# Completion semaphores for the output stores of the last layer's row groups, one per staging buffer

A Trainium2 kernel in raw Bass, reviewed for correctness before it was run.

## The reference

~~~python
import numpy as np
import jax
import jax.numpy as jnp
def _softmax(x, axis=-1):
    return jax.nn.softmax(x, axis=axis)
def _gelu(x):
    return jax.nn.gelu(x, approximate=True)
def _silu(x):
    return jax.nn.silu(x)
def _sigmoid(x):
    return jax.nn.sigmoid(x)
def _layernorm(x, axis=-1, eps=1e-05):
    m = jnp.mean(x, axis=axis, keepdims=True)
    v = jnp.var(x, axis=axis, keepdims=True)
    return (x - m) / jnp.sqrt(v + eps)
def _scatter_add(tgt, idx, src, axis=0):
    return tgt.at[idx].add(src)
def _segment_sum(src, seg, n):
    return jax.ops.segment_sum(src, seg, n)
kernel_name = 'mk_adj_ffn_d2_adj_r2_b4b8c9'
def setup_inputs(seed: int=0):
    np.random.seed(seed)
    _w = jnp.asarray
    def _rec_inputs():
        import jax
        import jax.numpy as jnp
        _gk = jax.random.key(seed)
        x = -0.0002928 + 1 * jax.random.normal(jax.random.fold_in(_gk, 1), (4096, 256), jnp.float32)
        _w = (1.0 + jnp.arange(4096, dtype=jnp.float32)) ** (-0.5)
        _w = _w / _w.mean()
        _pij = jnp.clip(0.00195312 * _w[:, None] * _w[None, :], 0.0, 1.0)
        _a = jax.random.uniform(jax.random.fold_in(_gk, 2), (4096, 4096)) < _pij
        _a = jnp.logical_or(_a, jnp.eye(4096, dtype=bool))
        _af = _a.astype(jnp.float32)
        adj = _af
        return (x, adj)
    x, adj = _rec_inputs()
    def _L0_gnn_setup():
        import jax, jax.numpy as jnp
        import numpy as np
        N = 4096
        F_IN = 256
        F_OUT = 256
        DENSITY = 0.01
        key = jax.random.key(seed)
        k_x, k_adj, k_w, k_b = jax.random.split(key, 4)
        input_features = jax.random.normal(k_x, (N, F_IN), dtype=jnp.float32)
        adj = (jax.random.uniform(k_adj, (N, N)) < DENSITY).astype(jnp.float32)
        idx = jnp.arange(N)
        adj = adj.at[idx, idx].set(1.0)
        W = jax.random.normal(k_w, (F_IN, F_OUT), dtype=jnp.float32) / np.sqrt(F_IN)
        b = jax.random.normal(k_b, (F_OUT,), dtype=jnp.float32) * 0.01
        return {'input_features': input_features, 'adj': adj, 'W': W, 'b': b}
    _L0_gnn_all = _L0_gnn_setup()
    _L0_gnn_in = {k: v for k, v in _L0_gnn_all.items() if k in ('W', 'b')}
    del _L0_gnn_all
    def _L0_ffn_setup():
        import jax, jax.numpy as jnp
        import numpy as np
        D_MODEL, D_FF, N_EXPERTS, TOP_K = (256, 1024, 8, 2)
        key = jax.random.key(seed)
        ks = jax.random.split(key, 7)
        B, S = (2, 1024)
        x = jax.random.normal(ks[0], (B, S, D_MODEL), dtype=jnp.float32)
        s1 = 1.0 / np.sqrt(D_MODEL)
        s2 = 1.0 / np.sqrt(D_FF)
        Wg = jax.random.normal(ks[1], (D_MODEL, N_EXPERTS), dtype=jnp.float32) * s1
        bg = jnp.zeros((N_EXPERTS,), dtype=jnp.float32)
        W1 = jax.random.normal(ks[2], (N_EXPERTS, D_MODEL, D_FF), dtype=jnp.float32) * s1
        b1 = jax.random.normal(ks[3], (N_EXPERTS, D_FF), dtype=jnp.float32) * s1
        W2 = jax.random.normal(ks[4], (N_EXPERTS, D_FF, D_MODEL), dtype=jnp.float32) * s2
        b2 = jax.random.normal(ks[5], (N_EXPERTS, D_MODEL), dtype=jnp.float32) * s2
        return {'x': x, 'Wg': Wg, 'bg': bg, 'W1': W1, 'b1': b1, 'W2': W2, 'b2': b2}
    _L0_ffn_all = _L0_ffn_setup()
    _L0_ffn_in = {k: v for k, v in _L0_ffn_all.items() if k in ('Wg', 'bg', 'W1', 'b1', 'W2', 'b2')}
    del _L0_ffn_all
    def _L1_gnn_setup():
        import jax, jax.numpy as jnp
        import numpy as np
        AVG_DEG = 32
        key = jax.random.key(seed)
        k1, k2, k3 = jax.random.split(key, 3)
        N, D_IN, D_OUT = (4096, 256, 256)
        x = jax.random.normal(k1, (N, D_IN), dtype=jnp.float32)
        u = jax.random.uniform(k2, (N, N), dtype=jnp.float32)
        A = (u < AVG_DEG / (2.0 * N)).astype(jnp.float32)
        A = A + A.T
        A = jnp.clip(A, 0.0, 1.0) * (1.0 - jnp.eye(N, dtype=jnp.float32))
        W = jax.random.normal(k3, (D_OUT, D_IN), dtype=jnp.float32) * (1.0 / np.sqrt(D_IN))
        b = jnp.zeros((D_OUT,), dtype=jnp.float32)
        return {'x': x, 'A': A, 'W': W, 'b': b}
    _L1_gnn_all = _L1_gnn_setup()
    _L1_gnn_in = {k: v for k, v in _L1_gnn_all.items() if k in ('W', 'b')}
    del _L1_gnn_all
    def _L1_ffn_setup():
        import jax, jax.numpy as jnp
        import numpy as np
        MARK_AX = 0
        OPCODE_BASE = 16
        OP_SHL = OPCODE_BASE + 23
        OP_SHR = OPCODE_BASE + 24
        ALU_LO = 64
        ALU_HI = 80
        AX_CARRY_LO = 96
        OUTPUT_LO = 128
        OUTPUT_HI = 144
        B, SEQ, D = (8, 16384, 256)
        key = jax.random.key(seed)
        ks = jax.random.split(key, 6)
        x = jax.random.uniform(ks[0], (B, SEQ, D), dtype=jnp.float32) * 0.4
        mark = (jax.random.uniform(ks[1], (B, SEQ)) < 0.75).astype(jnp.float32)
        op_sel = jax.random.randint(ks[2], (B, SEQ), 0, 3)
        lo = jax.random.randint(ks[3], (B, SEQ), 0, 16)
        hi = jax.random.randint(ks[4], (B, SEQ), 0, 16)
        sa = jax.random.randint(ks[5], (B, SEQ), 0, 16)
        oh = lambda idx: jax.nn.one_hot(idx, 16, dtype=jnp.float32)
        x = x.at[..., MARK_AX].set(mark)
        x = x.at[..., OP_SHL].set((op_sel == 1).astype(jnp.float32))
        x = x.at[..., OP_SHR].set((op_sel == 2).astype(jnp.float32))
        x = x.at[..., ALU_LO:ALU_LO + 16].set(oh(lo))
        x = x.at[..., ALU_HI:ALU_HI + 16].set(oh(hi))
        x = x.at[..., AX_CARRY_LO:AX_CARRY_LO + 16].set(oh(sa))
        return {'x_bd': x}
    _L1_ffn_all = _L1_ffn_setup()
    _L1_ffn_in = {k: v for k, v in _L1_ffn_all.items() if k in ()}
    del _L1_ffn_all
    return {'x': x, 'adj': adj, 'L0_gnn_W': _L0_gnn_in['W'], 'L0_gnn_b': _L0_gnn_in['b'], 'L0_ffn_Wg': _L0_ffn_in['Wg'], 'L0_ffn_bg': _L0_ffn_in['bg'], 'L0_ffn_W1': _L0_ffn_in['W1'], 'L0_ffn_b1': _L0_ffn_in['b1'], 'L0_ffn_W2': _L0_ffn_in['W2'], 'L0_ffn_b2': _L0_ffn_in['b2'], 'L1_gnn_W': _L1_gnn_in['W'], 'L1_gnn_b': _L1_gnn_in['b']}
def reference(x, adj, L0_gnn_W, L0_gnn_b, L0_ffn_Wg, L0_ffn_bg, L0_ffn_W1, L0_ffn_b1, L0_ffn_W2, L0_ffn_b2, L1_gnn_W, L1_gnn_b):
    import jax
    import jax.numpy as jnp
    def _L0_gnn_ref(input_features, adj, W, b):
        import jax, jax.numpy as jnp
        import numpy as np
        N = 4096
        F_IN = 256
        F_OUT = 256
        DENSITY = 0.01
        A = (adj != 0).astype(input_features.dtype)
        hidden = input_features @ W + b
        deg = jnp.sum(A, axis=0)
        return A @ hidden / deg[:, None]
    def _L0_ffn_ref(x, Wg, bg, W1, b1, W2, b2):
        import jax, jax.numpy as jnp
        import numpy as np
        D_MODEL, D_FF, N_EXPERTS, TOP_K = (256, 1024, 8, 2)
        B, S, D = x.shape
        xt = x.reshape(B * S, D)
        gate_logits = xt @ Wg + bg
        gate_scores = jax.nn.softmax(gate_logits, axis=-1)
        topk_scores, topk_idx = jax.lax.top_k(gate_scores, TOP_K)
        topk_scores = topk_scores / jnp.sum(topk_scores, axis=-1, keepdims=True)
        combine = jnp.sum(jax.nn.one_hot(topk_idx, N_EXPERTS, dtype=xt.dtype) * topk_scores[..., None], axis=1)
        h = jax.nn.gelu(jnp.einsum('td,edf->etf', xt, W1) + b1[:, None, :], approximate=False)
        expert_out = jnp.einsum('etf,efd->etd', h, W2) + b2[:, None, :]
        out = jnp.einsum('te,etd->td', combine, expert_out)
        return out.reshape(B, S, D)
    def _L1_gnn_ref(x, A, W, b):
        import jax, jax.numpy as jnp
        import numpy as np
        AVG_DEG = 32
        N = A.shape[0]
        A_t = A + jnp.eye(N, dtype=A.dtype)
        deg = jnp.sum(A_t, axis=1)
        d_inv_sqrt = jnp.where(deg > 0, jax.lax.rsqrt(deg), 0.0)
        adj_norm = A_t * d_inv_sqrt[:, None] * d_inv_sqrt[None, :]
        h = adj_norm @ x
        out = h @ W.T + b
        return jax.nn.relu(out)
    def _L1_ffn_ref(x_bd):
        import jax, jax.numpy as jnp
        import numpy as np
        MARK_AX = 0
        OPCODE_BASE = 16
        OP_SHL = OPCODE_BASE + 23
        OP_SHR = OPCODE_BASE + 24
        ALU_LO = 64
        ALU_HI = 80
        AX_CARRY_LO = 96
        OUTPUT_LO = 128
        OUTPUT_HI = 144
        B, SEQ, D = (8, 16384, 256)
        hot = x_bd > 0.5
        first16 = lambda off: jnp.argmax(hot[..., off:off + 16], axis=-1).astype(jnp.int32)
        lo = first16(ALU_LO)
        hi = first16(ALU_HI)
        sa = first16(AX_CARRY_LO)
        val = lo + 16 * hi
        shl = jnp.left_shift(val, sa) & 255
        shr = jnp.right_shift(val, sa)
        mark = hot[..., MARK_AX]
        is_shl = hot[..., OP_SHL]
        is_shr = jnp.logical_and(hot[..., OP_SHR], jnp.logical_not(is_shl))
        act_shl = jnp.logical_and(mark, is_shl)
        act_shr = jnp.logical_and(mark, is_shr)
        active = jnp.logical_or(act_shl, act_shr)
        res = jnp.where(act_shl, shl, jnp.where(act_shr, shr, 0))
        res = jnp.clip(res, 0, 255)
        rlo = res & 15
        rhi = res >> 4
        amp = 2.0 * active.astype(x_bd.dtype)
        add_lo = amp[..., None] * jax.nn.one_hot(rlo, 16, dtype=x_bd.dtype)
        add_hi = amp[..., None] * jax.nn.one_hot(rhi, 16, dtype=x_bd.dtype)
        out = x_bd.at[..., OUTPUT_LO:OUTPUT_LO + 16].add(add_lo)
        out = out.at[..., OUTPUT_HI:OUTPUT_HI + 16].add(add_hi)
        return out
    x = x + _L0_gnn_ref(_layernorm(x, axis=-1), adj, L0_gnn_W, L0_gnn_b)
    x = x + _L0_ffn_ref(_layernorm(x, axis=-1)[None], L0_ffn_Wg, L0_ffn_bg, L0_ffn_W1, L0_ffn_b1, L0_ffn_W2, L0_ffn_b2)[0]
    x = x + _L1_gnn_ref(_layernorm(x, axis=-1), adj, L1_gnn_W, L1_gnn_b)
    x = x + _L1_ffn_ref(_layernorm(x, axis=-1)[None])[0]
    return x
_drawn_inputs = setup_inputs
def setup_inputs(seed=0):
    import zlib
    import numpy as np
    out = dict(_drawn_inputs(seed))
    spreads = {'L0_ffn_bg': (0.0, 0.1), 'L1_gnn_b': (0.0, 0.1)}
    factors = {}
    for name, (base, spread) in spreads.items():
        noise = np.random.default_rng([zlib.crc32(name.encode()), seed]).standard_normal(out[name].shape)
        drawn = base * np.exp(spread * noise) if base else spread * noise
        out[name] = jnp.asarray(drawn.astype(out[name].dtype))
    for name, factor in factors.items():
        out[name] = (out[name] * factor).astype(out[name].dtype)
    return out
~~~

## The kernel before

This version failed with a semaphore race:

~~~text
SemaphoreRace: Activation (I-9182) waits for semaphore $233 out_stored >= 16, which can be met by Pool (I-8019) (incremented it to 16) and also by Pool (I-8053) (incremented it to 32): on hardware the wait may pass after either.
~~~

Parts that the change does not touch are left out, as marked.

~~~python
import concourse.bass as bass
from concourse import mybir
P = 128
T = 4096
NT = T // P
D = 256
DC = D // P
F = 1024
FC = F // P
E = 8
G = 8
NG = NT // G
SWEEP = 1024
NS = T // SWEEP
OT = SWEEP // P
RING = 8
NJG = NT // RING
RING2 = 16
EARLY = 4
HALF_SWEEP = 512
IB = SWEEP // HALF_SWEEP
SLOT = 256
SR = SLOT // P
MAX_SLOTS = (2 * T + E * (SLOT - 1)) // SLOT
MAX_PAIRS = (MAX_SLOTS + 1) // 2
BLOCKS = 2 * MAX_PAIRS * SR
WS = 64.0
YS = 256.0
EPS = 1e-5
# ... lines 30 to 33 left out
ALU = mybir.AluOpType
ACT = mybir.ActivationFunctionType
AX = mybir.AxisListType.X
ds = bass.ds
UNITS = 2 * E * DC
W2_UNIT0 = E * DC
LATE_UNIT0 = 28
LATE_ROWS_UNIT = 24
MIDDLE_RING = 4
PSUM_HOTS = 40
MORE_PAIRS = 2 * MAX_PAIRS
ROW = D + E
HOTS = 8
FLAG = 1.875
SUM_SCALE = 0.25
# ... lines 49 to 61 left out
def program(nc, x, adjT, W0, b0, Wg, bg, W1, b1t, W2, b2, WL, bL, identity, upper, out):
    ln_rows = nc.dram_tensor("ln_rows", [T + P, ROW], F32, kind="Internal").ap()
    x_rows = nc.dram_tensor("x_rows", [T + P, D], F32, kind="Internal").ap()
    end = nc.sbuf_usable_end - 32
    bottom = -(-nc.sbuf_base // 64) * 64
    X_AT = (end - NT * D * 4) // 64 * 64
    W_AT = X_AT + NT * D * 4 - UNITS * 2 * 1024 * 2
# ... lines 69 to 121 left out
    WORK_AT = keep.at
# ... lines 123 to 126 left out
    AFTER_AGG = work.at
    HALF_UNIT = 512
# ... lines 129 to 133 left out
    LATE_AT = W_AT - 16384
    adj_early = [Region(LATE_AT + k * 4096, W_AT)(f"adj_early{k}", [P, SWEEP], F32) for k in range(EARLY)]
    W2_u = W2.rearrange("e (h f p) d -> (e h) p f d", p=P, f=FC // 2)
    pb = [nc.alloc_psum_tensor(f"bank{i}", [P, 512], F32) for i in range(8)]
    sems = {}
    def sem(name):
        if name not in sems:
            sems[name] = nc.alloc_semaphore(name)
# ... lines 142 to 167 left out
    SUM_AT = w.at
    sum_hi = w("sum_hi", [P, DC, SWEEP], F16)
    sum_lo = w("sum_lo", [P, DC, SWEEP], F16)
    SUMS_END = w.at
# ... lines 172 to 174 left out
    SHARED_AT = w.at
# ... lines 176 to 238 left out
    LAST = D - 1
    BIG = 3.0e38
    UNIT_AT = {}
# ... lines 242 to 259 left out
    XT_FROM, ROWS_OUT_AT, ROWS_OUT_LAST = 14, 4, 20
    PIECES = ((0, 2), (2, 6), (8, 8), (16, 8), (24, 8))
# ... lines 262 to 931 left out
    FQ = FC // 2
    AHEAD = 4
# ... lines 934 to 937 left out
    UH = 1024 // D
# ... lines 939 to 1042 left out
                pe.wait_ge(sem("w2_parts"), e * 2 + 2)
                for q in range(FQ):
                    pe.wait_ge(sem("act_h_ready"), s * FQ + q + 1 + FQ)
                    for k in range(2):
                        f = 2 * q + k
                        for ah, wh in ((0, 0), (0, 1), (1, 0)):
                            for r in range(SR):
                                last = pe.matmul(pb[6 + r][:, 0:D], act_h[i][:, ah, f, r * P:(r + 1) * P],
                                                 experts[:, ds(e * DC + (W2_UNIT0 + f // UH), 1), wh,
                                                         (f % UH) * D:(f % UH + 1) * D].rearrange("p a n -> p (a n)"),
                                                 start=(f == 0 and (ah, wh) == (0, 0)), stop=(f == FC - 1 and ah == 1))
                last.then_inc(sem("y_ps_ready"), 1)
            pe.wait_ge(sem("rows_loaded0"), 16 * SR)
            transposes(0)
            first_layer(0, 0)
            next_transposes(1, 1, 1)
            with pe.Fori(0, more) as pr:
                first_layer(pr * 2 + 1, 1)
                next_transposes(pr * 2 + 2, 0, pr + 2)
                second_layer(pr * 2, 0)
                first_layer(pr * 2 + 2, 0)
                next_transposes(pr * 2 + 3, 1, pr + 2)
                second_layer(pr * 2 + 1, 1)
            first_layer(more * 2 + 1, 1)
            second_layer(more * 2, 0)
            second_layer(more * 2 + 1, 1)
        @block.scalar
        def _(a):
            a.sem_inc(sem("act_f_ready"), FQ)
            a.activation(warm[:, :], std[:, :], ACT.Gelu)
            more = a.value_load(table[0:1, MORE_PAIRS:MORE_PAIRS + 1], min_val=T // SLOT - 1, max_val=MAX_PAIRS - 1)
            with a.Fori(0, more + 1) as pr:
                for i in range(2):
                    s = pr * 2 + i
                    e = a.value_load(table[0:1, ds(s, 1)], min_val=0, max_val=E - 1)
                    for q in range(FQ):
                        a.wait_ge(sem("act_ps_ready"), s * FQ + q + 1)
                        a.wait_ge(sem("act_h_ready"), s * FQ + q + 1)
                        for k in range(2):
                            last = a.activation(act_f[q][:, k, :], pb[2 + q][:, k * SLOT:(k + 1) * SLOT], ACT.Gelu,
                                                bias=b1_sb[:, ds(e * FC + (2 * q + k), 1)], scale=1.0 / WS)
                        last.then_inc(sem("act_f_ready"), 1)
        @block.vector
        def _(v):
            v.sem_inc(sem("rT_ready"), 1)
            v.sem_inc(sem("act_h_ready"), FQ)
            v.sem_inc(sem("y_taken"), 2)
            v.sem_inc(sem("y_scaled"), SR)
            more = v.value_load(table[0:1, MORE_PAIRS:MORE_PAIRS + 1], min_val=T // SLOT - 1, max_val=MAX_PAIRS - 1)
            def take_rows(i):
                v.tensor_copy(rT[i][:, :, :, :].rearrange("p h c n -> p (h c n)"), pb[i][:, :].bitcast(F16)
                              ).then_inc(sem("rT_ready"), 1)
            def split_hidden(s, i):
                v.wait_ge(sem("y_ps_ready"), s + 1)
                for q in range(FQ):
                    v.wait_ge(sem("act_f_ready"), s * FQ + q + 1 + FQ)
                    hi = act_h[i][:, 0, 2 * q:2 * q + 2, :]
                    v.tensor_copy(hi, act_f[q][:, :, :]).then_inc(sem("act_hi_ready"), 1)
                    v.wait_ge(sem("act_hi_ready"), s * FQ + q + 1)
                    v.tensor_tensor(act_h[i][:, 1, 2 * q:2 * q + 2, :], act_f[q][:, :, :], hi, ALU.subtract
                                    ).then_inc(sem("act_h_ready"), 1)
            def next_rows(s, i):
                e = v.value_load(table[0:1, ds(s, 1)], min_val=0, max_val=E - 1)
                v.wait_ge(sem("rT_ps_ready"), s + 1 + 1)
                take_rows(i)
                v.tensor_copy(gates[:, ds(s * SR, SR)], row_gates[i][:, :, ds(e, 1)].rearrange("p r a -> p (r a)")
                              ).then_inc(sem("gates_taken"), 1)
            def split_late(k):
                v.wait_ge(sem("late_hi"), k + 1)
                v.scalar_tensor_tensor(out=experts[:, LATE_UNIT0 + k, 1, :], in0=late_stage[k][:, :], scalar=WS,
                                       in1=experts[:, LATE_UNIT0 + k, 0, :], op0=ALU.mult, op1=ALU.subtract
                                       ).then_inc(sem("w2_parts"), 1)
            def take_y(s, i):
                e = v.value_load(table[0:1, ds(s, 1)], min_val=0, max_val=E - 1)
                v.wait_ge(sem("y_ps_ready"), s + 1 + 2)
                v.wait_ge(sem("y_scaled"), s * SR + SR)
                v.wait_ge(sem("gates_taken"), s + 1)
                for r in range(SR):
                    last = v.scalar_tensor_tensor(out=y_f[:, r, :], in0=pb[6 + r][:, 0:D], scalar=1.0 / WS,
                                                  in1=b2_all[:, ds(e, 1), :].rearrange("p a d -> p (a d)"),
                                                  op0=ALU.mult, op1=ALU.add)
                last.then_inc(sem("y_taken"), 1)
                v.wait_ge(sem("y_taken"), s + 1 + 2)
                v.wait_ge(sem("y_free"), s + 1)
                for r in range(SR):
                    v.tensor_scalar(y[i][:, r, :], y_f[:, r, :], gates[:, ds(s * SR + r, 1)], None, ALU.mult
                                    ).then_inc(sem("y_scaled"), 1)
            v.sem_inc(sem("w2_parts"), LATE_UNIT0 - W2_UNIT0)
            for k in range(UNITS - LATE_UNIT0):
                split_late(k)
            next_rows(0, 0)
            split_hidden(0, 0)
            next_rows(1, 1)
            v.wait_ge(sem("b2_loaded"), 16)
            with v.Fori(0, more) as pr:
                for k in range(2):
                    s = pr * 2 + (k + 1)
                    split_hidden(s, (k + 1) % 2)
                    next_rows(s + 1, k)
                    take_y(s - 1, k)
            split_hidden(more * 2 + 1, 1)
            take_y(more * 2, 0)
            take_y(more * 2 + 1, 1)
    w = Region(WORK_AT, LATE_AT)
    feat = w("feat", [P, NT, 2, D], F16)
    agg_hi = w("agg_hi", [P, DC, SWEEP], F16)
    agg_lo = w("agg_lo", [P, DC, SWEEP], F16)
    w = Region(W_AT, X_AT)
    adj_g = adj_early + [w(f"adj_g{b}", [P, SWEEP], F32) for b in range(EARLY, RING2)]
    adj_1 = [flags_of(adj_g[b][:, :]) for b in range(RING2)]
    scale = w("scale", [P, G], F32)
    scaled = w("scaled", [P, 2, D], F32)
    grow = w("grow", [P, P], F32)
    dinv_y = w("dinv_y", [P, NT], F32)
    cnt = w("cnt", [P, NT], F32)
    root_in = w("root_in", [P, NT], F32)
    root = w("root", [P, NT], F32)
    square = w("square", [P, NT], F32)
    proj = w("proj", [P, 2, D], F32)
    made = [w(f"made{i}", [P, G, D], F32) for i in range(2)]
    factor = w("factor", [P, G], F32)
    shift = w("shift", [P, G], F32)
    LOOKED = 112
    z = w("z", [P, G, LOOKED], F32)
    rank = w("rank", [P, 3 * 16], F32)
    step16_i = w("step16_i", [P, 16], I32)
    step16 = w("step16", [P, 16], F32)
    hot = w("hot", [P, G, 3 * 16], F32)
    top = w("top", [P, G, 3], F32)
    idx = w("idx", [P, G, 3], F32)
    idx_i = w("idx_i", [P, G, 3], I32)
    val = w("val", [P, G], F32)
    val_i = w("val_i", [P, G], I32)
    sh_i = w("sh_i", [P, 2, G], I32)
    sh_f = w("sh_f", [P, 2, G], F32)
    flag = w("flag", [P, G, 3], F32)
    act2 = w("act2", [P, 2, G], F32)
    res = w("res", [P, G], F32)
    res_i = w("res_i", [P, G], I32)
    nib_i = w("nib_i", [P, G, 2], I32)
    nib = w("nib", [P, G, 2], F32)
    add32 = w("add32", [P, G, 2, 16], F32)
    out_v = out.rearrange("(n p) d -> p n d", p=P)
    x2_v = x_rows[0:T, :].rearrange("(n p) d -> p n d", p=P)
    MARK, OP_SHL, OP_SHR, ALU_LO, OUTPUT_LO = 0, 39, 40, 64, 128
    assert ALU_LO + 48 == LOOKED
    GROUPS = ((0, 8), (8, 8), (16, 8), (24, 4), (28, 4))
    LAST_GROUP = len(GROUPS) - 1
    assert sum(tiles for _, tiles in GROUPS) == NT
    ROWS_FROM = 3
    last_banks = [pb[k] for k in (2, 3, 6, 7)]
    def halves(s):
        return GROUPS[s][1] * P // HALF_SWEEP
    def sums_before(s):
        return sum(halves(i) * DC for i in range(s))
    def slot_of(s, j):
        return (s * NT + j) % RING2
    def loads_of(s, j):
        return ((s * NT + j) // RING2 + 1) * 16
    def own(s, j):
        return GROUPS[s][0] <= j < GROUPS[s][0] + GROUPS[s][1]
    def bank_of(s, k):
        return last_banks[k] if s == LAST_GROUP else other(s + 1)[k % 4]
    with nc.Block() as block:
        @block.sync
        def _(sp):
            def load_x2(g):
                at, tiles = PIECES[g]
                sp.dma_start(x_sb[:, at:at + tiles, :], x2_v[:, at:at + tiles, :]).then_inc(sem(f"x_loaded{g}"), 16)
            def load_tile(s, j):
                at, tiles = GROUPS[s]
                sp.wait_ge(sem("adj_g_used"), s * NT + j + 1)
                sp.dma_start(adj_g[slot_of(s, j)][:, 0:tiles * P], adj_v[j, :, at * P:(at + tiles) * P]
                             ).then_inc(sem(f"adj_g_full{slot_of(s, j)}"), 16)
            load_x2(0)
            for g in range(1, len(PIECES)):
                load_x2(g)
                if g < 4:
                    for j in range(g * 4, g * 4 + 4):
                        load_tile(0, j)
            for s in range(len(GROUPS)):
                for j in range(16 if s == 0 else 0, NT):
                    load_tile(s, j)
            at, tiles = GROUPS[LAST_GROUP]
            sp.wait_ge(sem("out_ready"), LAST_GROUP + 1)
            sp.dma_start(out_v[:, at:at + tiles, :], made[LAST_GROUP % 2][:, 0:tiles, :]).then_inc(sem("last_stored"), 16)
            sp.wait_ge(sem("last_stored"), 16)
        @block.gpsimd
        def _(pool):
            pool.iota(step16_i[:, :], [[1, 16]], base=0, channel_multiplier=0).then_inc(sem("step16_ready"), 1)
            def add_self(s, t):
                k = t - GROUPS[s][0]
                square_block = adj_g[slot_of(s, t)][:, k * P:(k + 1) * P]
                pool.wait_ge(sem(f"adj_g_full{slot_of(s, t)}"), loads_of(s, t))
                pool.tensor_tensor(square_block, square_block, grow[:, :], ALU.mult).then_inc(sem("self_scaled"), 1)
                pool.wait_ge(sem("self_scaled"), t + 1)
                pool.tensor_tensor(square_block, square_block, ident[:, :], ALU.add).then_inc(sem("self_added"), 1)
            def store(s):
                at, tiles = GROUPS[s]
                pool.wait_ge(sem("out_ready"), s + 1)
                pool.dma_start(out_v[:, at:at + tiles, :], made[s % 2][:, 0:tiles, :]).then_inc(sem("out_stored"), 16)
            pool.sem_inc(sem("feat_ready"), 2)
            pool.wait_ge(sem("grow_ready"), 1)
            for n in range(NT):
                if own(0, n):
                    add_self(0, n)
                pool.wait_ge(sem("feat_hi_ready"), n + 1)
                pool.tensor_tensor(feat[:, n, 1, :], scaled[:, n % 2, :], feat[:, n, 0, :], ALU.subtract
                                   ).then_inc(sem("feat_ready"), 1)
            for s in range(1, len(GROUPS)):
                at, tiles = GROUPS[s]
                for t in range(at, at + tiles):
                    add_self(s, t)
                store(s - 1)
            pool.wait_ge(sem("out_stored"), 16 * LAST_GROUP)
        @block.vector
        def _(v):
            v.sem_inc(sem("proj_ready"), 4)
            v.sem_inc(sem("x3_ready"), 2)
            v.tensor_scalar(grow[:, :], ident[:, :], 254.0, 1.0, ALU.mult, ALU.add).then_inc(sem("grow_ready"), 1)
            def count_roots():
                st = Steps(v, sem("v_root"))
                st.link(v.tensor_scalar(cnt[:, :], tail[:, :, 0], 1.0 / (FLAG * SUM_SCALE), 1.0, ALU.mult, ALU.add))
                v.tensor_scalar(root_in[:, :], cnt[:, :], 1e-30, None, ALU.max).then_inc(sem("cnt_ready"), 1)
                v.wait_ge(sem("cnt_root"), 1)
                st.link(v.reciprocal(dinv[:, :], root[:, :]))
                st.link(v.tensor_tensor(square[:, :], dinv[:, :], dinv[:, :], ALU.mult))
                st.link(v.tensor_tensor(root[:, :], square[:, :], root_in[:, :], ALU.mult))
                st.link(v.tensor_scalar(square[:, :], root[:, :], -0.5, 1.5, ALU.mult, ALU.add))
                st.link(v.tensor_tensor(root[:, :], square[:, :], dinv[:, :], ALU.mult))
                st.link(v.scalar_tensor_tensor(out=dinv[:, :], in0=cnt[:, :], scalar=0.0, in1=root[:, :],
                                               op0=ALU.is_gt, op1=ALU.mult))
            count_roots()
            st = Steps(v, sem("v_const2"))
            st.did(v.tensor_scalar(dinv_y[:, :], dinv[:, :], 1.0 / (YS * FLAG * SUM2_SCALE * WS), None, ALU.mult))
            v.wait_ge(sem("step16_ready"), 1)
            st.link(v.tensor_copy(step16[:, :], step16_i[:, :]))
            for k in range(3):
                st.did(v.tensor_scalar(rank[:, k * 16:(k + 1) * 16], step16[:, :], -1.0, 16.0, ALU.mult, ALU.add))
            st.wait()
            def factors(st, tiles, tag, turn):
                part = slice(0, tiles)
                st.wait()
                st.did(v.memset(carry[:, 1:2], 0.0))
                for b in range(tiles):
                    st.did(v.bn_aggr(mv[:, b, :], stats[:, b, :]))
                st.wait()
                v.tensor_scalar(ve[:, part], mv[:, part, 1], EPS, None, ALU.add).then_inc(sem(tag + "var_ready"), 1)
                v.wait_ge(sem(tag + "std_ready"), turn + 1)
                st.link(v.reciprocal(rstd[:, part], std[:, part]))
                st.link(v.tensor_tensor(nt1[:, part], rstd[:, part], rstd[:, part], ALU.mult))
                st.link(v.tensor_tensor(nt2[:, part], nt1[:, part], ve[:, part], ALU.mult))
                st.link(v.tensor_scalar(nt1[:, part], nt2[:, part], -0.5, 1.5, ALU.mult, ALU.add))
                st.link(v.tensor_tensor(rstd[:, part], nt1[:, part], rstd[:, part], ALU.mult))
            def low_sums(s):
                for k in range(halves(s) * DC):
                    ib, c = k // DC, k % DC
                    v.wait_ge(sem("agg_hi_ready"), sums_before(s) + k + 1)
                    v.scalar_tensor_tensor(out=agg_lo[:, c, ib * HALF_SWEEP:(ib + 1) * HALF_SWEEP], in0=mine(s)[k][:, :],
                                           scalar=SUM2_SCALE, in1=agg_hi[:, c, ib * HALF_SWEEP:(ib + 1) * HALF_SWEEP],
                                           op0=ALU.mult, op1=ALU.subtract).then_inc(sem("agg_lo_ready"), 1)
            def add_bias(n, bank):
                v.wait_ge(sem("proj_ps_ready"), n + 1)
                v.wait_ge(sem("x3_ready"), n + 1)
                v.scalar_tensor_tensor(out=proj[:, n % 2, :], in0=bank[:, 0:D], scalar=dinv_y[:, n:n + 1], in1=bL_all[:, :],
                                       op0=ALU.mult, op1=ALU.add).then_inc(sem("proj_ready"), 1)
            def add_relu(n):
                v.wait_ge(sem("proj_ready"), n + 1 + 4)
                v.scalar_tensor_tensor(out=x_sb[:, n, :], in0=proj[:, n % 2, :], scalar=0.0, in1=x_sb[:, n, :],
                                       op0=ALU.max, op1=ALU.add).then_inc(sem("x3_ready"), 1)
            def finish_rows(s, st):
                n, tiles = GROUPS[s]
                part = slice(0, tiles)
                factors(st, tiles, "n3_", s)
                if s:
                    v.wait_ge(sem("out_made"), n)
                st.link(v.tensor_scalar(factor[:, part], rstd[:, part], 1.0, None, ALU.add))
                v.scalar_tensor_tensor(out=shift[:, part], in0=mv[:, part, 0], scalar=-1.0, in1=rstd[:, part],
                                       op0=ALU.mult, op1=ALU.mult).then_inc(sem("factors_ready"), 1)
                for b in range(tiles):
                    st.did(v.tensor_scalar(z[:, b, :], x_sb[:, n + b, 0:LOOKED], mv[:, b, 0:1], rstd[:, b:b + 1],
                                           ALU.subtract, ALU.mult))
                st.wait()
                hot_s, top_s, idx_s, idx_is = hot[:, part, :], top[:, part, :], idx[:, part, :], idx_i[:, part, :]
                st.link(v.scalar_tensor_tensor(out=hot_s, in0=z[:, part, ALU_LO:ALU_LO + 48], scalar=0.5,
                                               in1=rank[:, :].unsqueeze(1).broadcast_to([P, tiles, 48]),
                                               op0=ALU.is_gt, op1=ALU.mult))
                st.link(v.tensor_reduce(top_s, hot_s.rearrange("p g (t k) -> p g t k", t=3), AX, ALU.max))
                st.link(v.tensor_scalar(idx_s, top_s, -1.0, 16.0, ALU.mult, ALU.add))
                st.link(v.scalar_tensor_tensor(out=idx_is, in0=top_s, scalar=0.0, in1=idx_s, op0=ALU.is_gt, op1=ALU.mult))
                st.link(v.tensor_copy(idx_s, idx_is))
                st.link(v.scalar_tensor_tensor(out=val_i[:, part], in0=idx[:, part, 1], scalar=16.0, in1=idx[:, part, 0],
                                               op0=ALU.mult, op1=ALU.add))
                st.did(v.tensor_tensor(sh_i[:, 0, part], val_i[:, part], idx_i[:, part, 2], ALU.logical_shift_left))
                st.did(v.tensor_tensor(sh_i[:, 1, part], val_i[:, part], idx_i[:, part, 2], ALU.logical_shift_right))
                st.did(v.tensor_scalar(flag[:, part, 0], z[:, part, MARK], 0.5, None, ALU.is_gt))
                st.did(v.tensor_scalar(flag[:, part, 1:3], z[:, part, OP_SHL:OP_SHR + 1], 0.5, None, ALU.is_gt))
                st.wait()
                st.link(v.tensor_single_scalar(sh_i[:, 0, part], sh_i[:, 0, part], 255, ALU.bitwise_and))
                st.did(v.tensor_copy(sh_f[:, :, part], sh_i[:, :, part]))
                st.did(v.tensor_tensor(act2[:, 0, part], flag[:, part, 0], flag[:, part, 1], ALU.mult))
                st.link(v.tensor_tensor(act2[:, 1, part], flag[:, part, 0], flag[:, part, 2], ALU.mult))
                st.link(v.tensor_tensor(val[:, part], act2[:, 0, part], act2[:, 1, part], ALU.is_lt))
                st.link(v.tensor_tensor(res[:, part], act2[:, 0, part], sh_f[:, 0, part], ALU.mult))
                st.link(v.tensor_tensor(sh_f[:, 0, part], val[:, part], sh_f[:, 1, part], ALU.mult))
                st.link(v.tensor_tensor(res[:, part], res[:, part], sh_f[:, 0, part], ALU.add))
                st.link(v.tensor_scalar(res_i[:, part], res[:, part], 0.0, 255.0, ALU.max, ALU.min))
                st.did(v.tensor_single_scalar(nib_i[:, part, 0], res_i[:, part], 15, ALU.bitwise_and))
                st.did(v.tensor_single_scalar(nib_i[:, part, 1], res_i[:, part], 4, ALU.arith_shift_right))
                st.link(v.tensor_tensor(act2[:, 0, part], act2[:, 0, part], val[:, part], ALU.add))
                st.did(v.tensor_scalar(act2[:, 1, part], act2[:, 0, part], 2.0, None, ALU.mult))
                st.link(v.tensor_copy(nib[:, part, :], nib_i[:, part, :]))
                st.link(v.tensor_tensor(add32[:, part, :, :], step16[:, :].unsqueeze(1).unsqueeze(1).broadcast_to([P, tiles, 2, 16]),
                                        nib[:, part, :].unsqueeze(3).broadcast_to([P, tiles, 2, 16]), ALU.is_equal))
                flat = add32[:, part, :, :].rearrange("p g t k -> p g (t k)")
                st.link(v.tensor_tensor(flat, flat, act2[:, 1, part].unsqueeze(2).broadcast_to([P, tiles, 32]), ALU.mult))
                hit = made[s % 2][:, part, OUTPUT_LO:OUTPUT_LO + 32]
                v.wait_ge(sem("out_made"), n + tiles)
                v.tensor_tensor(hit, hit, flat, ALU.add).then_inc(sem("out_ready"), 1)
            st = Steps(v, sem("v_norm2"))
            for g, (at, tiles) in enumerate(PIECES):
                v.wait_ge(sem(f"x_loaded{g}"), 32)
                st.wait()
                st.did(v.memset(carry[:, 0:1], 0.0))
                for b in range(tiles):
                    st.did(v.bn_stats(stats[:, b, :], x_sb[:, at + b, :]))
                factors(st, tiles, "n2_", g)
                st.link(v.scalar_tensor_tensor(out=scale[:, 0:tiles], in0=rstd[:, 0:tiles], scalar=YS, in1=dinv[:, at:at + tiles],
                                               op0=ALU.mult, op1=ALU.mult))
                for k in range(tiles):
                    v.wait_ge(sem("feat_ready"), at + k + 1)
                    v.tensor_scalar(scaled[:, (at + k) % 2, :], x_sb[:, at + k, :], mv[:, k, 0:1], scale[:, k:k + 1],
                                    ALU.subtract, ALU.mult).then_inc(sem("scaled_ready"), 1)
            st = Steps(v, sem("v_norm3"))
            for s, (n, tiles) in enumerate(GROUPS):
                low_sums(s)
                for k in range(tiles + 2):
                    if k < tiles:
                        add_bias(n + k, bank_of(s, k))
                    if 1 <= k <= tiles:
                        add_relu(n + k - 1)
                    if k >= 2:
                        v.wait_ge(sem("x3_ready"), n + k - 2 + 1 + 2)
                        tile_stats(v, st, k - 2, x_sb[:, n + k - 2, :])
                finish_rows(s, st)
        @block.scalar
        def _(a):
            def high_sums(s):
                a.wait_ge(sem("adj_g_used"), (s + 1) * NT + RING2)
                if s:
                    a.wait_ge(sem("proj_ps_ready"), GROUPS[s][0])
                for k in range(halves(s) * DC):
                    ib, c = k // DC, k % DC
                    a.activation(agg_hi[:, c, ib * HALF_SWEEP:(ib + 1) * HALF_SWEEP], mine(s)[k][:, :], ACT.Copy,
                                 scale=SUM2_SCALE).then_inc(sem("agg_hi_ready"), 1)
            def make_rows(s):
                n, tiles = GROUPS[s]
                a.wait_ge(sem("factors_ready"), s + 1)
                if s >= 2:
                    a.wait_ge(sem("out_stored"), 16 * (s - 1))
                for b in range(tiles):
                    a.activation(made[s % 2][:, b, :], x_sb[:, n + b, :], ACT.Identity, bias=shift[:, b:b + 1], scale=factor[:, b:b + 1]
                                 ).then_inc(sem("out_made"), 1)
            a.wait_ge(sem("cnt_ready"), 1)
            a.activation(root[:, :], root_in[:, :], ACT.Sqrt).then_inc(sem("cnt_root"), 1)
            for g, (at, tiles) in enumerate(PIECES):
                norm_root(a, "n2_", g)
                for n in range(at, at + tiles):
                    a.wait_ge(sem("scaled_ready"), n + 1)
                    a.copy(feat[:, n, 0, :], scaled[:, n % 2, :]).then_inc(sem("feat_hi_ready"), 1)
            for s in range(len(GROUPS)):
                high_sums(s)
                norm_root(a, "n3_", s)
                make_rows(s)
        @block.tensor
        def _(pe):
            pe.sem_inc(sem("adj_g_used"), RING2)
            def tile_sums(s, j):
                b = slot_of(s, j)
                pe.wait_ge(sem(f"adj_g_full{b}"), loads_of(s, j))
                if s == 0:
                    pe.wait_ge(sem("feat_ready"), j + 1 + 2)
                if own(s, j):
                    pe.wait_ge(sem("self_added"), j + 1)
                for h in range(2):
                    for c in range(DC):
                        for ib in range(halves(s)):
                            last = pe.matmul(mine(s)[ib * DC + c][:, :], feat[:, j, h, c * P:(c + 1) * P],
                                             adj_1[b][:, ib * HALF_SWEEP:(ib + 1) * HALF_SWEEP],
                                             start=(j == 0 and h == 0), stop=(j == NT - 1 and h == 1))
                last.then_inc(sem("adj_g_used"), 1)
            def rows_out(s, k):
                project(pe, bank_of(s, k)[:, 0:D], agg_hi, agg_lo, slice(k * P, (k + 1) * P), wLs, D).then_inc(sem("proj_ps_ready"), 1)
            for s in range(len(GROUPS)):
                if s >= 2:
                    pe.wait_ge(sem("proj_ready"), GROUPS[s - 1][0] + 4)
                for j in range(NT):
                    tile_sums(s, j)
                    k = j - ROWS_FROM
                    if s and 0 <= k < GROUPS[s - 1][1]:
                        if k == 0:
                            pe.wait_ge(sem("agg_lo_ready"), sums_before(s))
                        if k >= 4:
                            pe.wait_ge(sem("proj_ready"), GROUPS[s - 1][0] + k + 1)
                        rows_out(s - 1, k)
            pe.wait_ge(sem("agg_lo_ready"), sums_before(len(GROUPS)))
            pe.wait_ge(sem("proj_ready"), GROUPS[LAST_GROUP][0] + 4)
            for k in range(GROUPS[LAST_GROUP][1]):
                rows_out(LAST_GROUP, k)
def kernel(x, adj, L0_gnn_W, L0_gnn_b, L0_ffn_Wg, L0_ffn_bg, L0_ffn_W1, L0_ffn_b1, L0_ffn_W2, L0_ffn_b2, L1_gnn_W, L1_gnn_b):
    import numpy as np
    import concourse.bacc as bacc
    from concourse.bass_utils import run_bass_kernel_spmd
    arrays = {
        "x": np.asarray(x),
        "adjT": np.asarray(adj).T,
        "W0": np.asarray(L0_gnn_W), "b0": np.asarray(L0_gnn_b),
        "Wg": np.asarray(L0_ffn_Wg), "bg": np.asarray(L0_ffn_bg),
        "W1": np.asarray(L0_ffn_W1),
        "b1t": np.asarray(L0_ffn_b1).reshape(E, FC, P).transpose(2, 0, 1).reshape(P, E * FC),
        "W2": np.asarray(L0_ffn_W2), "b2": np.asarray(L0_ffn_b2),
        "WL": np.asarray(L1_gnn_W).T, "bL": np.asarray(L1_gnn_b),
        "identity": np.eye(P, dtype=np.float32),
        "upper": np.triu(np.ones((P, P), np.float32), 1),
    }
    arrays = {f"in_{k}": np.ascontiguousarray(a) for k, a in arrays.items()}
    nc = bacc.Bacc("TRN2", target_bir_lowering=False, num_devices=1)
    args = [nc.dram_tensor(k, a.shape, mybir.dt.from_np(a.dtype), kind="ExternalInput").ap() for k, a in arrays.items()]
    out = nc.dram_tensor("out", (T, D), F32, kind="ExternalOutput").ap()
    program(nc, *args, out)
    r = run_bass_kernel_spmd(nc, [arrays], core_ids=[0])
    return r.results[0]["out"]
~~~

## The change

The last block builds its output rows in two alternating buffers, `made[0]` and `made[1]`, and Pool stores one group while the next is made. The change gives each buffer its own completion semaphore, `out_stored0` and `out_stored1`. ScalarE's wait before reusing a buffer then names only stores out of that buffer, which removes the ambiguity between two stores in flight on one count. Pool's closing wait is rewritten to drain both semaphores.

~~~diff
--- before.py
+++ after.py
@@ -1239,9 +1239,9 @@
                 pool.tensor_tensor(square_block, square_block, ident[:, :], ALU.add).then_inc(sem("self_added"), 1)
             def store(s):
                 at, tiles = GROUPS[s]
                 pool.wait_ge(sem("out_ready"), s + 1)
-                pool.dma_start(out_v[:, at:at + tiles, :], made[s % 2][:, 0:tiles, :]).then_inc(sem("out_stored"), 16)
+                pool.dma_start(out_v[:, at:at + tiles, :], made[s % 2][:, 0:tiles, :]).then_inc(sem(f"out_stored{s % 2}"), 16)
             pool.sem_inc(sem("feat_ready"), 2)
             pool.wait_ge(sem("grow_ready"), 1)
             for n in range(NT):
                 if own(0, n):
@@ -1253,9 +1253,10 @@
                 at, tiles = GROUPS[s]
                 for t in range(at, at + tiles):
                     add_self(s, t)
                 store(s - 1)
-            pool.wait_ge(sem("out_stored"), 16 * LAST_GROUP)
+            for k in range(2):
+                pool.wait_ge(sem(f"out_stored{k}"), 16 * (LAST_GROUP + 1 - k) // 2)
         @block.vector
         def _(v):
             v.sem_inc(sem("proj_ready"), 4)
             v.sem_inc(sem("x3_ready"), 2)
@@ -1398,9 +1399,9 @@
             def make_rows(s):
                 n, tiles = GROUPS[s]
                 a.wait_ge(sem("factors_ready"), s + 1)
                 if s >= 2:
-                    a.wait_ge(sem("out_stored"), 16 * (s - 1))
+                    a.wait_ge(sem(f"out_stored{s % 2}"), s // 2 * 16)
                 for b in range(tiles):
                     a.activation(made[s % 2][:, b, :], x_sb[:, n + b, :], ACT.Identity, bias=shift[:, b:b + 1], scale=factor[:, b:b + 1]
                                  ).then_inc(sem("out_made"), 1)
             a.wait_ge(sem("cnt_ready"), 1)
~~~

## The check

The check is the build for the chip, then a run in the instruction-level simulator with its race detector on. The run must end, and the outputs must be finite and agree with the reference within bounds. The ways it can end:

A. it passes
B. a data race: two accesses to the same memory (SBUF, PSUM or DRAM) that nothing orders, a PSUM bank conflict among them
C. a semaphore race: a wait that different increments can meet, or an increment or clear that is not ordered with a wait and can change what the wait sees
D. deadlock or hang: instructions wait on each other for ever, whether the build finds the cycle, the simulator stops, or the run times out
E. NaN or inf turns up in an output or on the way
F. wrong values: finite, but they differ from the reference by more than the check allows
G. a read of memory that was never written or still holds another tile's data, or an access out of bounds
H. the build refuses the kernel: no space, an operand or instruction that the hardware rules do not allow, or a check of the builder such as low-precision accumulation
I. the chip stops the program with an error

## The review, before the run

**Increments.** `GROUPS` has five entries, so `LAST_GROUP` is 4. Pool calls `store(s - 1)` for s = 1..4, which gives stores 0, 1, 2 and 3. With `sem(f"out_stored{s % 2}")`, stores 0 and 2 bring `out_stored0` to 32, and stores 1 and 3 bring `out_stored1` to 32. Group 4 is stored by SP, whose DMA increments `last_stored`. No other line shown raises either semaphore.

**ScalarE's reuse waits.** `a.wait_ge(sem(f"out_stored{s % 2}"), s // 2 * 16)` evaluates from left to right.
- s=2 waits for `out_stored0` >= 16, which is store 0.
- s=3 waits for `out_stored1` >= 16, which is store 1.
- s=4 waits for `out_stored0` >= 32, which is store 2.

All three values can be reached. Store 2 needs `out_ready` >= 3. VectorE raises that only after `out_made` covers group 2, and ScalarE makes group 2 only after its wait on store 0. Stores sharing a semaphore are therefore never in flight together, and each wait has one possible satisfier. This follows the Trainium skill's DMA page, which asks for one semaphore per in-flight slot. The reported race is closed.

**Pool's closing wait.** The line is `pool.wait_ge(sem(f"out_stored{k}"), 16 * (LAST_GROUP + 1 - k) // 2)`. In Python `*` and `//` have equal precedence and associate to the left.
- k=0 gives 16 * 5 = 80, and 80 // 2 = **40**.
- k=1 gives 16 * 4 = 64, and 64 // 2 = 32.

The number of stores per buffer was meant to be `(5 - k) // 2`, which is 2 for both buffers, so both waits should be 32. Without parentheses around the division, the odd count for k=0 leaves half a store in the product. `out_stored0` stops at 32, so a wait for 40 is never met. Pool sits on its last instructions after every other engine has finished its stream, and the block cannot end. This is the place that deserves the least trust.

**Could something else supply the missing 8?** SP's final store uses `last_stored`. No `sem_inc` on `out_stored0` appears. The old code used the single name `out_stored`, so the omitted phases have no visible reason to touch the new name.

**Data in the `made` buffers.** Pool's DMA reads `made[s % 2]` after `out_ready` >= s+1. ScalarE rewrites that buffer two groups later, after the matching store. SP reads `made[0]` for group 4 after `out_ready` >= 5. These are safe.

**`factor` and `shift`.** VectorE overwrites them only after `v.wait_ge(sem("out_made"), n)`, when ScalarE has consumed the previous group. Safe.

**PSUM in the last group.** PE waits for `proj_ready` at `GROUPS[LAST_GROUP][0] + 4` = 32, which is the seed of 4 plus 28 finished tiles, before it reuses banks 2, 3, 6 and 7. Unchanged and safe.

**Pool's order before the end.** `add_self(s, t)` for a group's own tiles precedes `store(s - 1)`. PE therefore gets `self_added` for group s before Pool blocks on `out_ready`. There is no cycle here.

**Semaphore supply.** The change adds one semaphore. The old report shows `out_stored` as number 233. If numbers ascend, roughly eighteen first uses follow it, so one more should still fit in 256. This is a small residual risk of a build refusal.

**Numerics, shapes and uninitialised reads.** The change touches no arithmetic, operand or layout.

The stores and arithmetic should complete, after which Pool waits forever for 40 on a semaphore that ends at 32.

A 2%, B 1%, C 2%, D 92%, E 0%, F 1%, G 0%, H 2%, I 0%

Forecast: D

## The result

The version deadlocked.

~~~text
DeadlockException: Deadlock detected!
simulate(): machine quiescent with 5 timeline(s) still parked — deadlock:
  core 0 I-10685: parked on SemWait { wait: SyncWait { sync_type: semaphore, id: 97, ant_name: Some("barrier_Pool_Activation_PE_DVE_SP_release"), wait_mode: sem_ge_imm, wait_value: Some(1), wait_reg: None }, receive_overhead_ns: 4 }
  core 0 I-10687: parked on SemWait { wait: SyncWait { sync_type: semaphore, id: 97, ant_name: Some("barrier_Pool_Activation_PE_DVE_SP_release"), wait_mode: sem_ge_imm, wait_value: Some(1), wait_reg: None }, receive_overhead_ns: 12 }
  core 0 I-10689: parked on SemWait { wait: SyncWait { sync_type: semaphore, id: 97, ant_name: Some("barrier_Pool_Activation_PE_DVE_SP_release"), wait_mode: sem_ge_imm, wait_value: Some(1), wait_reg: None }, receive_overhead_ns: 11 }
  core 0 I-10691: parked on SemWait { wait: SyncWait { sync_type: semaphore, id: 97, ant_name: Some("barrier_Pool_Activation_PE_DVE_SP_release"), wait_mode: sem_ge_imm, wait_value: Some(1), wait_reg: None }, receive_overhead_ns: 0 }
  core 0 I-8091: parked on SemWait { wait: SyncWait { sync_type: semaphore, id: 233, ant_name: Some("out_stored0"), wait_mode: sem_ge_imm, wait_value: Some(40), wait_reg: None }, receive_overhead_ns: 8 }
  The program has branches, so an instruction said to be still to come may never run.
  Core 0: PL is stuck at I-8091 (EventSemaphore, just after kernel.py:1243): out_stored0 (Sem233) is 32 and must be >= 40. Everything found on this core that adds to it has run; PL I-8071 (DMACopy, kernel.py:1243) is the last in program order.
  Core 0: DVE is stuck at I-10689 (EventSemaphore, just after kernel.py:1362): barrier_Pool_Activation_PE_DVE_SP_release (Sem97) is 0 and must be >= 1. PL I-10694 (EventSemaphore) would add 4, but comes 4 instructions after I-8091, where PL is stuck.
  Core 0: ACT is stuck at I-10685 (EventSemaphore, just after kernel.py:1405): barrier_Pool_Activation_PE_DVE_SP_release (Sem97) is 0 and must be >= 1. PL I-10694 (EventSemaphore) would add 4, but comes 4 instructions after I-8091, where PL is stuck.
  Core 0: SP is stuck at I-10691 (EventSemaphore, just after kernel.py:1228): barrier_Pool_Activation_PE_DVE_SP_release (Sem97) is 0 and must be >= 1. PL I-10694 (EventSemaphore) would add 4, but comes 4 instructions after I-8091, where PL is stuck.
  Core 0: PE is stuck at I-10687 (EventSemaphore, just after kernel.py:154): barrier_Pool_Activation_PE_DVE_SP_release (Sem97) is 0 and must be >= 1. PL I-10694 (EventSemaphore) would add 4, but comes 4 instructions after I-8091, where PL is stuck.
~~~

## The repair

A later version passed the same check. Against the failing version:

~~~diff
--- before.py
+++ after.py
@@ -1249,19 +1249,19 @@
                 pool.wait_ge(sem("feat_hi_ready"), n + 1)
                 pool.tensor_tensor(feat[:, n, 1, :], scaled[:, n % 2, :], feat[:, n, 0, :], ALU.subtract
                                    ).then_inc(sem("feat_ready"), 1)
             for s in range(1, len(GROUPS)):
                 at, tiles = GROUPS[s]
                 for t in range(at, at + tiles):
                     add_self(s, t)
                 store(s - 1)
             for k in range(2):
-                pool.wait_ge(sem(f"out_stored{k}"), 16 * (LAST_GROUP + 1 - k) // 2)
+                pool.wait_ge(sem(f"out_stored{k}"), (LAST_GROUP + 1 - k) // 2 * 16)
         @block.vector
         def _(v):
             v.sem_inc(sem("proj_ready"), 4)
             v.sem_inc(sem("x3_ready"), 2)
             v.tensor_scalar(grow[:, :], ident[:, :], 254.0, 1.0, ALU.mult, ALU.add).then_inc(sem("grow_ready"), 1)
             def count_roots():
                 st = Steps(v, sem("v_root"))
                 st.link(v.tensor_scalar(cnt[:, :], tail[:, :, 0], 1.0 / (FLAG * SUM_SCALE), 1.0, ALU.mult, ALU.add))
                 v.tensor_scalar(root_in[:, :], cnt[:, :], 1e-30, None, ALU.max).then_inc(sem("cnt_ready"), 1)
~~~

## Why

**The fault.** The cause is one line in Pool's closing loop:

`pool.wait_ge(sem(f"out_stored{k}"), 16 * (LAST_GROUP + 1 - k) // 2)`

`*` and `//` have equal precedence and group from the left, so the product is formed before it is halved. `GROUPS` has five entries, so `LAST_GROUP` is 4. For k=0 the target is 16 * 5 = 80, then 80 // 2 = 40. For k=1 it is 16 * 4 = 64, then 32.

**What the semaphore can reach.** The loop `for s in range(1, len(GROUPS))` calls `store(s - 1)` for s = 1 to 4, so Pool issues stores 0, 1, 2 and 3. The index `s % 2` inside `store` sends stores 0 and 2 to `out_stored0` and stores 1 and 3 to `out_stored1`. Each store adds 16, so both semaphores end at 32. Group 4 is stored by SP and counts on `last_stored`.

**Order of events.** In Pool's program the last increment of `out_stored0` is the DMA of store 2, which the tool names I-8071. The wait I-8091 comes later on the same engine and asks for 40. The tool states the rest: `out_stored0 (Sem233) is 32 and must be >= 40`, and `Everything found on this core that adds to it has run`.

This is not a cycle. Pool waits for increments that no instruction makes. VectorE, ScalarE, SP and TensorE have finished their work and are parked at the barrier that closes the block, at a count of 0. The release that adds 4 is Pool's I-10694, four instructions after I-8091, so Pool's wait holds all five.

The message gives kernel.py:1243, which by the diff's line numbers is the `dma_start` inside `store`. It says only that the wait is "just after" that line. The value 40 is what identifies the closing loop.

**The repair.** The single changed line reads `(LAST_GROUP + 1 - k) // 2 * 16`. It rounds down to whole stores first: 5 // 2 = 2 and 4 // 2 = 2, so both targets are 32. For k=1 the value does not change. For k=0 it drops from 40 to 32.

This is a cure and does not weaken the check. 32 is the full count of both stores on that semaphore, so Pool still leaves the block only when all four of its stores have landed. The later version passed the whole check.

**What has nothing to do with it.** The split into two semaphores and ScalarE's wait, `a.wait_ge(sem(f"out_stored{s % 2}"), s // 2 * 16)`, are untouched by the repair. They answer the earlier semaphore race. The version that keeps them passed with the race detector on, so the check found no fault in them there.

**What is not settled.** In the failing run Pool never got past k=0, so that run does not show the k=1 wait passing. The later version, with the same 32, does. The behaviour on a chip was not run.

## On a chip

The fault would also do harm on a chip: no instruction in the code lifts `out_stored0` above 32, so Pool would never pass its wait and the execute would not complete. The Trainium skill's page "Debugging Trainium Hangs" lists unsatisfiable semaphore waits among the causes of hangs, and describes an execute that outlives its timeout as ending in `NRT_TIMEOUT` or status 1204. This was not run on a chip.

## The review in hindsight

The review was right. The deciding step was to evaluate the closing wait for both values of k instead of reading it as "half the stores, times 16". It got 40 and 32, and set them against a separate count of the four `store` calls by parity, 32 on each semaphore. The simulator reported exactly that pair, 32 against 40.

It then asked whether another line could supply the missing 8, and found none in the printed code. It also foresaw the shape of the stop, with Pool on its last instructions and the other engines finished.

The check of ScalarE's waits was useful as well. A count of the same kind is written there as `s // 2 * 16`, with the division first, and comes out at 16, 16 and 32. The small chances left on a full semaphore table and on the first race returning did not materialise. No real flaw stands out.

## What to carry to other kernels

When one completion semaphore is split into several, recount every wait that used the old one, the closing drain included, with real numbers for each index. Here four stores divide evenly over two buffers, yet the numerator `LAST_GROUP + 1 - k` is 5 for k=0, and that odd number breaks the formula. A DMA here adds 16, and the Trainium skill's page "DMA: Bandwidth & Descriptors" says to wait for multiples of 16, so a target such as 40, on a semaphore that nothing but such DMAs raises, is wrong on sight. In integer arithmetic, divide to whole transfers first, check that number against the transfers issued, and multiply by 16 afterwards.
